# A change to a kernel

A Trainium2 kernel in Tile for eight cores. Each change is traced through the code before it is run; then its result is given, and at the end why.

## The inputs

From the reference program:

~~~python
kernel_name = 'mk_adaln_ffn_d2_seqx_r8_6ee376'
~~~

The reference program's inputs, by name, type and shape, before any split over the cores:

~~~text
x: bfloat16 [32, 128, 128]
fside_BxS_0: bfloat16 [32, 128]
cond_1024: bfloat16 [32, 128]
L0_cond_coeffs: bfloat16 [3, 3, 3]
L0_ffn_Wg: bfloat16 [128, 8]
L0_ffn_bg: bfloat16 [8]
L0_ffn_W1: bfloat16 [8, 128, 256]
L0_ffn_b1: bfloat16 [8, 256]
L0_ffn_W2: bfloat16 [8, 256, 128]
L0_ffn_b2: bfloat16 [8, 128]
L1_cond_Wx: bfloat16 [128, 128]
L1_cond_Wh: bfloat16 [128, 128]
L1_cond_b: bfloat16 [128]
L1_ffn_ln_scale: bfloat16 [128]
L1_ffn_ln_bias: bfloat16 [128]
L1_ffn_gate_w: bfloat16 [8, 128]
L1_ffn_Wg: bfloat16 [8, 128, 256]
L1_ffn_Wu: bfloat16 [8, 128, 256]
L1_ffn_Wd: bfloat16 [8, 256, 128]
L1_ffn_sWg: bfloat16 [128, 256]
L1_ffn_sWu: bfloat16 [128, 256]
L1_ffn_sWd: bfloat16 [256, 128]
~~~

## The kernel

This version passes the check below.

~~~python
import numpy as np
import ml_dtypes
from concourse import mybir
F32 = mybir.dt.float32
BF = mybir.dt.bfloat16
FP16 = mybir.dt.float16
AF = mybir.ActivationFunctionType
OP = mybir.AluOpType
AX = mybir.AxisListType
E = 8
D = 128
NB = 32
W = 2 * NB
SWEEPS = 5
POOL_E = (4, 5)
def input_shard_spec():
    b = ("core_a", "core_b", "hbm")
    return {
        "x": (b, None, None),
        "fside_BxS_0": (b, None),
        "cond_1024": (b, None),
    }
def _bc(ap, n):
    return ap.unsqueeze(len(ap.shape)).to_broadcast(list(ap.shape) + [n])
def _top2_gates(nc, pool, pre, lg, inv_t, eps, gt, w):
    v = nc.vector
    t3 = lambda n: pool.tile([128, 2, E], F32, name=pre + n)
    t2 = lambda n: pool.tile([128, 2], F32, name=pre + n)
    z, s2, rd = t2("z"), t2("s2"), t2("rd")
    mx, d, th, sel, den, ex, es = (t3(n) for n in "mx d th sel den ex es".split())
    for r in range(2):
        v.max(out=mx[:, r, :], in_=lg[:, r, :])
    yield
    w.tensor_tensor(d[:], lg, _bc(mx[:, :, 0], E), OP.subtract)
    yield
    v.tensor_tensor(sel[:], lg, _bc(mx[:, :, 1], E), OP.is_ge)
    yield
    nc.scalar.activation(th[:], d[:], AF.Tanh, scale=0.5 * inv_t)
    yield
    w.tensor_scalar(den[:], th[:], -1.0, 1.0, OP.mult, OP.add)
    v.reciprocal(den[:], den[:])
    yield
    w.tensor_scalar(ex[:], th[:], 1.0, None, OP.add)
    w.tensor_tensor(ex[:], ex[:], den[:], OP.mult)
    yield
    w.tensor_tensor(es[:], ex[:], sel[:], OP.mult)
    yield
    v.tensor_reduce(z[:], ex[:], AX.X, OP.add)
    v.tensor_reduce(s2[:], es[:], AX.X, OP.add)
    yield
    v.scalar_tensor_tensor(rd[:], z[:], float(eps), s2[:], OP.mult, OP.add)
    v.reciprocal(rd[:], rd[:])
    yield
    w.tensor_tensor(gt, es[:], _bc(rd[:], E), OP.mult)
    yield
def kernel(tc, ins, outs):
    nc = tc.nc
    out = outs[0]
    v, s, pe, g = nc.vector, nc.scalar, nc.tensor, nc.gpsimd
    const_np = np.zeros((128, 140), np.float32)
    const_np[:, :128] = np.eye(128)
    for n in range(4):
        for a in range(3):
            for b in range(3):
                r = n * 9 + a * 3 + b
                const_np[r, 128:132] = (a >= 1, a == 0, a == 2, a != 2)
                const_np[r, 132:136] = (b >= 1, b == 0, b == 2, b != 2)
                const_np[r, 136 + n] = 1
    const_d = nc.inline_tensor(const_np.astype(ml_dtypes.bfloat16), "constbf")
    with tc.sbuf_pool(name="const", bufs=1) as cp, tc.sbuf_pool(name="work", bufs=1) as wp, \
            tc.sbuf_pool(name="rot", bufs=3) as rp, tc.psum_pool(name="ps", bufs=1) as pp:
        def A(shape=(128, 512), dt=F32, name="pA"):
            return pp.tile(list(shape), dt, name=name, tag="A", bufs=5)
        s.preload_act_table(AF.Gelu)
        f, c = ins["fside_BxS_0"], ins["cond_1024"]
        FC = [cp.tile([36, 128], BF, name=f"FC{i}") for i in range(2)]
        nc.sync.dma_start(out=FC[1][:], in_=c[:, :].unsqueeze(1).to_broadcast([4, 9, 128]))
        CT = cp.tile([128, 140], BF, name="CT")
        nc.scalar.dma_start(out=CT[:], in_=const_d[:])
        nc.sync.dma_start(out=FC[0][:], in_=f[:, :].unsqueeze(1).to_broadcast([4, 9, 128]))
        I = CT[:, 0:128]
        mk = CT[0:36, 128:140]
        cf = cp.tile([36, 3], BF, name="cf")
        nc.gpsimd.dma_start(
            out=cf[:], in_=ins["L0_cond_coeffs"][:, :, :].rearrange("a b c -> (a b) c").unsqueeze(0).to_broadcast([4, 9, 3])
        )
        X = []
        for h in range(2):
            xt = cp.tile([128, 2, D], BF, name=f"X{h}")
            nc.scalar.dma_start(
                out=xt[:], in_=ins["x"][2 * h:2 * h + 2, :, :].flatten().rearrange("(p r d) -> p r d", p=128, r=2)
            )
            X.append(xt)
        W1 = cp.tile([128, E, 256], BF, name="W1")
        W2 = cp.tile([128, E, 2, D], BF, name="W2")
        w1v = ins["L0_ffn_W1"][:, :, :].rearrange("e d h -> d e h")
        w2v = ins["L0_ffn_W2"][:, :, :].rearrange("e (p c) d -> p e c d", c=2)
        b1r = cp.tile([8, 256], BF, name="b1r")
        b2r = cp.tile([8, D], BF, name="b2r")
        nc.sync.dma_start(out=b1r[:], in_=ins["L0_ffn_b1"][:, :])
        nc.sync.dma_start(out=W1[:, 0:4, :], in_=w1v[:, 0:4, :])
        nc.sync.dma_start(out=W2[:, 0:4], in_=w2v[:, 0:4])
        Wx = cp.tile([128, 128], BF, name="Wx")
        Wh = cp.tile([128, 128], BF, name="Wh")
        nc.sync.dma_start(out=Wx[:], in_=ins["L1_cond_Wx"][:, :])
        nc.sync.dma_start(out=Wh[:], in_=ins["L1_cond_Wh"][:, :])
        nc.sync.dma_start(out=W1[:, 4:8, :], in_=w1v[:, 4:8, :])
        nc.sync.dma_start(out=W2[:, 4:8], in_=w2v[:, 4:8])
        nc.sync.dma_start(out=b2r[:], in_=ins["L0_ffn_b2"][:, :])
        Wg0 = cp.tile([128, E], BF, name="Wg0")
        nc.gpsimd.dma_start(out=Wg0[:], in_=ins["L0_ffn_Wg"][:, :])
        dz = cp.tile([128, 512], BF, name="dz")
        v.memset(dz[:], 0.0)
        bgp = cp.tile([128, 2, E], BF, name="bgp")
        v.memset(bgp[:], 0.0)
        nc.gpsimd.dma_start(out=bgp[0:1, :, :], in_=ins["L0_ffn_bg"][:].unsqueeze(0).to_broadcast([2, E]).unsqueeze(0))
        gwr = cp.tile([8, 128], BF, name="gwr")
        nc.gpsimd.dma_start(out=gwr[:], in_=ins["L1_ffn_gate_w"][:, :])
        lnr = cp.tile([2, 128], BF, name="lnr")
        nc.gpsimd.dma_start(out=lnr[0:1, :], in_=ins["L1_ffn_ln_scale"][:].unsqueeze(0))
        nc.gpsimd.dma_start(out=lnr[1:2, :], in_=ins["L1_ffn_ln_bias"][:].unsqueeze(0))
        bpad = cp.tile([128, 128], BF, name="bpad")
        v.memset(bpad[:], 0.0)
        nc.gpsimd.dma_start(out=bpad[0:1, :], in_=ins["L1_cond_b"][:].unsqueeze(0))
        hc4 = cp.tile([4, 128], BF, name="hc4")
        nc.gpsimd.dma_start(out=hc4[:], in_=c[:, :])
        Wg = cp.tile([128, 9, 256], BF, name="Wg")
        Wu = cp.tile([128, 9, 256], BF, name="Wu")
        Wd = cp.tile([128, 9, 2, D], BF, name="Wd")
        nc.gpsimd.dma_start(out=Wg[:, 8, :], in_=ins["L1_ffn_sWg"][:, :])
        nc.gpsimd.dma_start(out=Wu[:, 8, :], in_=ins["L1_ffn_sWu"][:, :])
        nc.gpsimd.dma_start(out=Wd[:, 8], in_=ins["L1_ffn_sWd"][:, :].rearrange("(p c) d -> p c d", c=2))
        nc.gpsimd.dma_start(out=Wg[:, 0:8, :], in_=ins["L1_ffn_Wg"][:, :, :].rearrange("e d h -> d e h"))
        nc.gpsimd.dma_start(out=Wu[:, 0:8, :], in_=ins["L1_ffn_Wu"][:, :, :].rearrange("e d h -> d e h"))
        nc.gpsimd.dma_start(out=Wd[:, 0:8], in_=ins["L1_ffn_Wd"][:, :, :].rearrange("e (p c) d -> p e c d", c=2))
        e0 = cp.tile([128, 128], BF, name="e0")
        v.memset(e0[:], 0.0)
        v.memset(e0[0:1, :], 1.0)
        ones16 = cp.tile([128, 256], BF, name="ones16")
        v.memset(ones16[:], 1.0)
        one1 = cp.tile([128, 1], FP16, name="one1")
        v.memset(one1[:], 1.0)
        mh = cp.tile([128, 2], F32, name="mh")
        g.memset(mh[:], -0.5)
        m128 = cp.tile([128, 128], F32, name="m128")
        g.memset(m128[:], 1.0 / 128)
        F36 = cp.tile([36, 3, 128], BF, name="F36")
        G36 = cp.tile([36, 2, 256], BF, name="G36")
        b1T = cp.tile([128, 2, 8], F32, name="b1T")
        h0T = cp.tile([128, 4], FP16, name="h0T")
        class Half:
            pass
        a, b = Half(), Half()
        for h, z in enumerate((a, b)):
            z.h = h
            z.xT = cp.tile([128, 256], BF, name=f"xT{h}")
            z.dW = cp.tile([128, 256], BF, name=f"dW{h}")
            z.gt0 = cp.tile([128, 2, E], F32, name=f"gtA{h}")
            z.gt1 = cp.tile([128, 2, E], F32, name=f"gtB{h}")
            z.yT = cp.tile([128, 256], BF, name=f"yT{h}")
            z.xp = cp.tile([128, 256], FP16, name=f"xp{h}")
            z.H = cp.tile([128, 256], FP16, name=f"H{h}")
            z.ends = [cp.tile([128, 2, NB + 1], FP16, name=f"end{h}{i}") for i in range(2)]
            z.mine = cp.tile([128, 2, D], BF, name=f"mine{h}")
            z.oes = {}
        y1 = [wp.tile([36, 128], BF, name=f"y1{i}") for i in range(2)]
        y2 = [wp.tile([36, 128], BF, name=f"y2{i}") for i in range(2)]
        def warm(n):
            wz = A(name="wz")
            for _ in range(n):
                pe.matmul(wz[:], dz[:, 0:128], dz[:], start=True, stop=True)
        def powers():
            mf = wp.tile([36, 12], F32, name="mf")
            v.tensor_copy(mf[:], mk)
            s.activation(y1[0][:], FC[0][:], AF.Identity, scale=mf[:, 0:1], bias=mf[:, 1:2])
            s.activation(y2[0][:], FC[0][:], AF.Identity, scale=mf[:, 2:3], bias=mf[:, 3:4])
            v.tensor_scalar(y1[1][:], FC[1][:], mf[:, 4:5], mf[:, 5:6], OP.mult, OP.add)
            v.tensor_scalar(y2[1][:], FC[1][:], mf[:, 6:7], mf[:, 7:8], OP.mult, OP.add)
            gtab(0)
            gtab(1)
            for i in (2, 1, 0):
                v.scalar_tensor_tensor(F36[:, i, :], y1[0][:], cf[:, i:i + 1], y2[0][:], OP.mult, OP.mult)
        def gtab(n):
            gv = G36[:, n // 2].rearrange("p (c n q) -> p n c q", c=2, n=2)[:, n % 2]
            v.scalar_tensor_tensor(gv, y1[1][:].rearrange("p (q c) -> p c q", c=2), mk[:, 8 + n:9 + n],
                                   y2[1][:].rearrange("p (q c) -> p c q", c=2), OP.mult, OP.mult)
        def transp(z):
            wps = A((128, 256), BF, name="wps")
            for r in range(2):
                pe.transpose(wps[:, r * 128:(r + 1) * 128], X[z.h][:, r, :], I)
            s.copy(z.xT[:], wps[:])
        def cond(z):
            h = z.h
            P01 = pp.tile([128, 2, 256], F32, name="P01", tag="r", bufs=2)
            P2 = A((128, 256), name="P2") if h == 0 else pp.tile([128, 512], F32, name="P2", tag="r", bufs=2)[:, 0:256]
            for i in (2, 1, 0):
                pe.matmul(P2[:] if i == 2 else P01[:, i, :], F36[:, i, :], G36[:, h, :], start=True, stop=True)
            yield
            ta = wp.tile([128, 256], F32, name=f"ta{h}")
            v.tensor_tensor(ta[:], z.xT[:], P2[:], OP.mult)
            yield
            v.tensor_tensor(ta[:], ta[:], P01[:, 1, :], OP.add)
            yield
            v.tensor_tensor(ta[:], ta[:], z.xT[:], OP.mult)
            yield
            v.tensor_tensor(z.dW[:], ta[:], P01[:, 0, :], OP.add)
            yield
        def router0(z):
            h = z.h
            lp = A((128, 2, E), name="lp")
            pe.matmul(lp[:].rearrange("p r e -> p (r e)"), e0[:], bgp[:].rearrange("p r e -> p (r e)"), start=True,
                      stop=False, skip_group_check=True)
            for r in range(2):
                pe.matmul(lp[:, r, :], z.dW[:, r * 128:(r + 1) * 128], Wg0[:], start=False, stop=r == 1,
                          skip_group_check=True)
            lg = wp.tile([128, 2, E], F32, name=f"lg{h}")
            v.tensor_copy(lg[:], lp[:])
            yield
            yield from _top2_gates(nc, wp, f"a{h}", lg[:], 1.0 / 5.0, 1e-9, z.gt0[:], v)
            z.gb = wp.tile([128, 2, E], BF, name=f"gb0{h}")
            v.tensor_copy(z.gb[:], z.gt0[:])
            yield
        def gates_t(z):
            gTp = A((8, 256), name="gTp")
            for r in range(2):
                pe.matmul(gTp[:, r * 128:(r + 1) * 128], z.gb[:, r, :], I, start=True, stop=True)
            z.gT = wp.tile([8, 256], BF, name=f"gT{z.h}")
            v.tensor_copy(z.gT[:], gTp[:])
        def up0(z, e):
            z.u = A((128, 2, 256), name="u")
            z.hh = rp.tile([128, 2, 256], BF, name="h0", tag="h0")
            for cc in range(2):
                pe.matmul(z.u[:, cc, :], W1[:, e, cc::2], z.dW[:], start=True, stop=True)
        def gelu0(z, e, cc):
            s.activation(z.hh[:, cc, :], z.u[:, cc, :], AF.Gelu, bias=b1T[:, cc, e:e + 1])
        def down0(z, e, hh):
            if e % 2 == 0:
                z.oe = A((128, 2, 2, D), name="oe")
                z.oes[e] = z.oe
            for r in range(2):
                for cc in range(2):
                    pe.matmul(z.oe[:, e % 2, r, :], hh[:, cc, r * 128:(r + 1) * 128], W2[:, e, cc, :],
                              start=cc == 0, stop=cc == 1)
        def prod0(z, e, k=None):
            if k != 1:
                z.pr = rp.tile([128, 2, 2, D], BF, name="pr", tag="pr")
            if k is None:
                gv_ = z.gt0[:, :, e:e + 2].rearrange("p r e -> p e r")
                v.tensor_tensor(z.pr[:], z.oes[e][:], _bc(gv_, D), OP.mult)
            else:
                v.tensor_tensor(z.pr[:, k], z.oe[:, k], _bc(z.gt0[:, :, e + k], D), OP.mult)
        def accum0(z, pr, e, ks=(0, 1)):
            for k in ks:
                for r in range(2):
                    pe.matmul(z.yp[:, r * 128:(r + 1) * 128], pr[:, k, r, :], I, start=e + k + r == 0, stop=False,
                              skip_group_check=True)
        def experts0(z):
            z.yp = pp.tile([128, 256], F32, name="yp", tag="acc", bufs=1)
            up0(z, 0)
            cur = (z.u, z.hh)
            yield
            pend, prev = {}, None
            for e in range(E):
                z.u, z.hh = cur
                gelu0(z, e, 0)
                yield
                gelu0(z, e, 1)
                if e + 1 < E:
                    up0(z, e + 1)
                    nxt = (z.u, z.hh)
                if e:
                    down0(z, e - 1, prev)
                if e == 5:
                    gates_t(z)
                    accum0(z, pend.pop(0), 0)
                for p in ({2: (0,), 4: (2,), 6: (4,)}, {4: (0, 2), 6: (4,)})[z.h].get(e, ()):
                    prod0(z, p)
                    pend[p] = z.pr
                if e == 6:
                    accum0(z, pend.pop(2), 2)
                    pe.matmul(z.yp[:], b2r[:], z.gT[:], start=False, stop=False, skip_group_check=True)
                    z.ps = sweep_bank(z, False)
                prev = cur[1]
                cur = nxt
                if e == E - 1:
                    prod0(z, 6, 0)
                    accum0(z, pend.pop(4), 4)
                    z.tail = prev
                yield
        def tail0(z):
            down0(z, E - 1, z.tail)
            prod0(z, 6, 1)
            yield
            accum0(z, z.pr, 6, (0,))
            xp = A((128, 256), name="xp")
            pe.matmul(xp[:], Wx[:], z.xT[:], start=True, stop=False)
            pe.matmul(xp[:], bpad[:], ones16[:], start=False, stop=False)
            yield
            accum0(z, z.pr, 6, (1,))
            v.tensor_copy(z.yT[:], z.yp[:])
            yield
            yv = classes(z.yT)
            for ch in range(2):
                pe.matmul(z.ps[:, 2 * ch:2 * ch + 2], Wx[:], yv[:, ch], start=False, stop=False, skip_group_check=True)
            yield
            pe.matmul(xp[:], Wx[:], z.yT[:], start=False, stop=True)
            v.tensor_scalar(z.xp[:], xp[:], 60000.0, -60000.0, OP.min, OP.max)
            yield
        def classes(tile_):
            return tile_[:].rearrange("p (c n q ch) -> p ch c n q", c=2, n=2, ch=2)
        def step_bank():
            return pp.tile([128, 8, 2, NB], F32, name="step", tag="r", bufs=2)
        def sweep_bank(z, stop, ps=None):
            ps = step_bank() if ps is None else ps
            xv = classes(z.xT)
            for ch in range(2):
                pe.matmul(ps[:, 2 * ch:2 * ch + 2], Wx[:], xv[:, ch], start=ch == 0, stop=False, skip_group_check=True)
            pe.matmul(ps[:, 0:4], bpad[:], ones16[:], start=False, stop=stop, skip_group_check=True)
            return ps
        def cls(ap, k):
            return ap.rearrange("p (c n q ch) -> p c ch n q", c=2, n=2, ch=2)[:, k % 2, k // 2]
        def steps(z, ps, prev, last, end):
            for k in range(4):
                if prev is not None:
                    pe.matmul(ps[:, k], Wh[:], prev, start=False, stop=True, skip_group_check=True)
                if last:
                    dst = cls(z.H[:], k)
                elif k == 3:
                    dst = end[:, :, 1:1 + NB]
                else:
                    st = rp.tile([128, 2, NB], FP16, name="st", tag=f"st{z.h}")
                    dst = st[:]
                s.activation(dst, ps[:, k], AF.Tanh)
                prev = dst
                yield
        def guess(z):
            for i in range(2):
                g.tensor_copy(z.ends[i][:, :, 0:1], h0T[:, 2 * z.h:2 * z.h + 2].unsqueeze(2))
            yield from steps(z, sweep_bank(z, True, A((128, 8, 2, NB), name="gs")), None, False, z.ends[1])
        def rnn(z):
            for w in range(SWEEPS):
                if w == 0:
                    ps = z.ps
                else:
                    ps = step_bank()
                    xv = classes(z.xp)
                    for ch in range(2):
                        pe.matmul(ps[:, 2 * ch:2 * ch + 2], I, xv[:, ch], start=ch == 0, stop=False,
                                  skip_group_check=True)
                yield from steps(z, ps, z.ends[(w + 1) % 2][:, :, 0:NB], w == SWEEPS - 1, z.ends[w % 2])
        def consts1():
            cps = pp.tile([128, 512], F32, name="cps", tag="r", bufs=2)
            gwp, lnp, mean_p, cb_p = cps[:, 0:8], cps[:, 8:10], cps[:, 16:24], cps[:, 24:32]
            pe.matmul(gwp, gwr[:], I[0:8, 0:8], start=True, stop=True)
            pe.matmul(lnp, lnr[:], I[0:2, 0:2], start=True, stop=True)
            gw = cp.tile([128, 8], F32, name="gw")
            v.tensor_copy(gw[:], gwp)
            ln = cp.tile([128, 2], F32, name="ln")
            v.tensor_copy(ln[:], lnp)
            gs = cp.tile([128, 8], F32, name="gs")
            v.tensor_scalar(gs[:], gw[:], ln[:, 0:1], None, OP.mult)
            lnb = cp.tile([128, 128], F32, name="lnb")
            v.tensor_copy(lnb[:], ln[:, 1:2].to_broadcast([128, 128]))
            yield
            pe.matmul(mean_p, m128[:], gs[:], start=True, stop=True)
            pe.matmul(cb_p, lnb[:], gw[:], start=True, stop=True)
            gc = cp.tile([128, 8], F32, name="gc")
            v.tensor_tensor(gc[:], gs[:], mean_p, OP.subtract)
            v.tensor_copy(Rt[:, 0:8], gc[:])
            v.tensor_tensor(Rt[:, 9:17], gc[:], Rt[:, 0:8], OP.subtract)
            v.memset(Rt[:, 8:9], 1.0)
            v.tensor_copy(cb[:], cb_p)
            yield
        Rt = cp.tile([128, 17], BF, name="Rt")
        cb = cp.tile([128, 8], F32, name="cb")
        def router1(z):
            h = z.h
            hsq = wp.tile([128, 256], FP16, name=f"hsq{h}")
            v.tensor_tensor(hsq[:], z.H[:], z.H[:], OP.mult)
            yield
            rl = A((128, 2, 10), name="rl")
            for r in range(2):
                cs = slice(r * 128, (r + 1) * 128)
                pe.matmul(rl[:, r, 0:9], z.H[:, cs], Rt[:, 0:9], start=r == 0, stop=False, skip_group_check=True)
                pe.matmul(rl[:, r, 0:8], z.H[:, cs], Rt[:, 9:17], start=False, stop=False, skip_group_check=True)
                pe.matmul(rl[:, r, 9:10], hsq[:, cs], one1[:], start=False, stop=r == 1, skip_group_check=True)
            yield
            rs = wp.tile([128, 2, 10], F32, name=f"rs{h}")
            s.copy(rs[:], rl[:])
            mu2 = wp.tile([128, 2], F32, name=f"mu2{h}")
            g.tensor_tensor(mu2[:], rs[:, :, 8], rs[:, :, 8], OP.mult)
            g.tensor_scalar(mu2[:], mu2[:], -1.0 / 128, None, OP.mult)
            var = wp.tile([128, 2], F32, name=f"var{h}")
            g.tensor_tensor(var[:], rs[:, :, 9], mu2[:], OP.add)
            g.tensor_scalar(var[:], var[:], 1.0 / 128, 1e-5, OP.mult, OP.add)
            v.tensor_scalar(var[:], var[:], 1e-5, None, OP.max)
            rstd = wp.tile([128, 2], F32, name=f"rstd{h}")
            g.tensor_tensor(rstd[:], var[:], mh[:], OP.pow)
            lg = wp.tile([128, 2, E], F32, name=f"lgb{h}")
            g.tensor_tensor(lg[:], rs[:, :, 0:8], _bc(rstd[:], E), OP.mult)
            g.tensor_tensor(lg[:], lg[:], cb[:].unsqueeze(1).to_broadcast([128, 2, E]), OP.add)
            yield
            yield from _top2_gates(nc, wp, f"b{h}", lg[:], 1.0, 1e-5, z.gt1[:], g)
        ORDERS = [[8] + list(range(8)), list(range(8)) + [8]]
        def g1(z, e):
            z.gp = A((128, 2, 256), name="gp")
            for cc in range(2):
                pe.matmul(z.gp[:, cc, :], Wg[:, e, cc::2], z.H[:], start=True, stop=True)
        def u1(z, e):
            z.up = A((128, 2, 256), name="up")
            for cc in range(2):
                pe.matmul(z.up[:, cc, :], Wu[:, e, cc::2], z.H[:], start=True, stop=True)
        def experts1(z, rt):
            nxt = lambda n: [next(rt, None) for _ in range(n)]
            oe, pend, ts, wait = None, [], {}, []
            ORDER = ORDERS[z.h]
            n = len(ORDER)
            def acc():
                if z.acc is None:
                    z.acc = pp.tile([128, 2, D], F32, name="acc", tag="acc", bufs=1)
                    for r in range(2):
                        pe.matmul(z.acc[:, r, :], z.yT[:, r * 128:(r + 1) * 128], I, start=r == 0, stop=False,
                                  skip_group_check=True)
                return z.acc
            def accum(last):
                p = pend.pop(0)
                accf = acc()[:].rearrange("p r d -> p (r d)")
                for k in range(2):
                    pe.matmul(accf, I, p[:, k].rearrange("p r d -> p (r d)"), start=False, stop=last and k == 1,
                              skip_group_check=True)
            def prods():
                while wait:
                    pe_, po = wait.pop(0)
                    p = rp.tile([128, 2, 2, D], BF, name="pr1", tag="pr")
                    gv_ = z.gt1[:, :, pe_ - 1:pe_ + 1].rearrange("p r e -> p e r")
                    v.tensor_tensor(p[:], po[:], _bc(gv_, D), OP.mult)
                    pend.append(p)
            def down(j):
                nonlocal oe
                e, t = ORDER[j], ts.pop(j)
                if e == 8:
                    for r in range(2):
                        for cc in range(2):
                            pe.matmul(acc()[:, r, :], t[:, cc, r * 128:(r + 1) * 128], Wd[:, e, cc, :],
                                      start=False, stop=j == n - 1 and r + cc == 2, skip_group_check=True)
                    return
                if e % 2 == 0:
                    oe = A((128, 2, 2, D), name="oe1") if z.h == 0 else \
                        pp.tile([128, 2, 2, D], F32, name="oe1", tag="r", bufs=2)
                for r in range(2):
                    for cc in range(2):
                        pe.matmul(oe[:, e % 2, r, :], t[:, cc, r * 128:(r + 1) * 128], Wd[:, e, cc, :],
                                  start=cc == 0, stop=cc == 1)
                if e % 2 == 1:
                    wait.append((e, oe))
            done = 0
            z.acc = None
            next(rt)
            g1(z, ORDER[0])
            yield
            u1(z, ORDER[0])
            next(rt)
            yield
            next(rt)
            for i in range(n):
                e = ORDER[i]
                gp, up = z.gp, z.up
                sg = rp.tile([128, 2, 256], BF, name="sg", tag="sg")
                ts[i] = rp.tile([128, 2, 256], BF, name="t1", tag="t1", bufs=4)
                s.activation(sg[:], gp[:], AF.Silu)
                if i + 1 < n:
                    g1(z, ORDER[i + 1])
                nxt((0, 0, 1, 2, 1)[i] if i < 5 else 0)
                yield
                if e in POOL_E:
                    us = rp.tile([128, 2, 256], BF, name="us", tag="us")
                    s.copy(us[:], up[:])
                    g.tensor_tensor(ts[i][:], sg[:], us[:], OP.mult)
                else:
                    v.tensor_tensor(ts[i][:], sg[:], up[:], OP.mult)
                nxt((0, 0, 2, 1, 9)[i] if i < 5 else 0)
                if len(pend) > 1:
                    accum(False)
                lag = 2 if i and ORDER[i - 1] in POOL_E else 1
                while done <= i - lag:
                    down(done)
                    done += 1
                if i >= 4:
                    prods()
                if i + 1 < n:
                    u1(z, ORDER[i + 1])
                yield
            if ORDER[-1] == 8:
                prods()
                while pend:
                    accum(False)
                while done < n:
                    down(done)
                    done += 1
            else:
                while done < n:
                    down(done)
                    done += 1
                prods()
                yield
                while pend:
                    accum(len(pend) == 1)
            v.tensor_tensor(z.mine[:], z.acc[:], X[z.h][:], OP.add)
            yield
        def ship(z):
            h = z.h
            every = cp.tile([128, 8, 256], BF, name=f"every{h}")
            with tc.collective(replica_groups=[list(range(8))], shared_outs=[every[:]], sems=1) as cc_:
                (recv,) = cc_.sems
                cc_.remote_dma_broadcast_einops(every[:], z.mine[:].rearrange("p r d -> p (r d)"), remote_sem=recv,
                                                repeat="R p f -> S p R f")
                cc_.wait_inc(recv, 16, acquire=[every[:]])
            ov = out[:, :, :].rearrange("(R h n) t d -> h R (n t d)", R=8, h=2)[h].rearrange("R (p f) -> p R f", p=128)
            nc.sync.dma_start(out=ov, in_=every[:])
        def step(gen, n=1):
            ok = True
            for _ in range(n):
                ok = next(gen, 0) is None
            return ok
        def drain(*gens):
            gens = list(gens)
            while gens:
                gens = [q for q in gens if step(q)]
        ET = mybir.EngineType
        with tc.manual_schedule(engines={ET.PE, ET.Activation, ET.DVE}):
            warm(8)
            powers()
            transp(a)
            gtab(2)
            b1p = A((128, 2, 8), name="b1p")
            for cc in range(2):
                pe.matmul(b1p[:, cc, :], b1r[:, cc::2], I[0:8, 0:8], start=True, stop=True)
            transp(b)
            warm(1)
            ca = cond(a)
            step(ca)
            warm(4)
            cb_ = cond(b)
            step(ca, 1)
            gtab(3)
            drain(ca)
            v.tensor_copy(b1T[:], b1p[:])
            l0a, l0b = experts0(a), experts0(b)
            rt = router0(a)
            step(l0a, 2)
            step(rt, 1)
            step(l0a, 2)
            step(cb_)
            step(rt, 3)
            step(l0a, 1)
            step(cb_)
            drain(rt)
            h0p = A((128, 4), name="h0p")
            pe.matmul(h0p[:], hc4[:], I[0:4, 0:4], start=True, stop=True)
            v.tensor_scalar(h0T[:], h0p[:], 60000.0, -60000.0, OP.min, OP.max)
            step(l0a, 2)
            cs = consts1()
            step(cs)
            step(cb_, 1)
            step(l0a, 1)
            ga, gb = guess(a), guess(b)
            while step(ga):
                step(l0a)
                step(cb_)
            drain(cb_)
            rtb = router0(b)
            step(l0a, 2)
            step(cs)
            step(l0a, 2)
            step(l0b, 1)
            drain(l0a)
            ta, tb = tail0(a), tail0(b)
            ra, rb = rnn(a), rnn(b)
            step(ta)
            step(l0b, 1)
            step(ta)
            step(l0b, 1)
            step(ta)
            step(rtb, 1)
            step(l0b, 1)
            step(ta)
            step(ra)
            step(ta)
            step(l0b, 1)
            step(rtb, 1)
            step(ra)
            step(l0b, 1)
            step(rtb, 1)
            n = 0
            while step(ra):
                step(rtb, 4)
                if not step(l0b):
                    break
                n += 1
                if n in (2, 4, 5, 7):
                    step(gb)
            s.preload_act_table(AF.Silu)
            while step(tb):
                step(ra)
            while step(ra):
                warm(1)
                step(rb)
            l1a = experts1(a, router1(a))
            while step(l1a):
                if not step(rb):
                    break
            drain(rb)
            l1b = experts1(b, router1(b))
            step(l1b)
            while step(l1a):
                step(l1b, 2)
            step(l1b, 4)
            ship(a)
            drain(l1b)
            ship(b)
~~~

## The check

Each version is built for the chip and then run in the instruction-level simulator with its race detector on. The run must end, and the outputs must be finite and agree with the reference within bounds. A version can fail by a data race, a semaphore race, a deadlock, NaN or inf, wrong values, a read of memory that it has not written, or a refusal by the build. The simulator fills memory that was never written with NaN and refuses most reads of bytes that still belong to an earlier tile. Tile gives a tile its slot at its first write; tiles of one tag take their slots in the order in which the code first writes them, while other ready work may be reordered; a deadlock over slots is found when the kernel is built.

## Change 1, to the kernel above

~~~diff
--- before.py
+++ after.py
@@ -12,6 +12,7 @@
 NB = 32
 W = 2 * NB
 SWEEPS = 5
+TOL = 2.0 ** -9
 POOL_E = (4, 5)
 def input_shard_spec():
     b = ("core_a", "core_b", "hbm")
@@ -348,6 +349,63 @@
                         pe.matmul(ps[:, 2 * ch:2 * ch + 2], I, xv[:, ch], start=ch == 0, stop=False,
                                   skip_group_check=True)
                 yield from steps(z, ps, z.ends[(w + 1) % 2][:, :, 0:NB], w == SWEEPS - 1, z.ends[w % 2])
+        def verify(z):
+            d = wp.tile([128, 2, NB - 1], F32, name=f"vd{z.h}")
+            v.tensor_tensor(d[:], cls(z.H[:], 3)[:, :, 0:NB - 1], z.ends[SWEEPS % 2][:, :, 1:NB], OP.subtract)
+            v.tensor_scalar(d[:], d[:], 0.0, TOL, OP.abs_max, OP.is_le)
+            yield
+            cn = wp.tile([128, 1], F32, name=f"vc{z.h}")
+            v.tensor_reduce(cn[:], d[:].rearrange("p n q -> p (n q)"), AX.X, OP.add)
+            yield
+            vp = A((1, 1), name="vp")
+            pe.matmul(vp[:], cn[:], m128[:, 0:1], start=True, stop=True)
+            z.bad = wp.tile([1, 1], mybir.dt.int32, name=f"bad{z.h}")
+            v.tensor_scalar(z.bad[:], vp[:], 2.0 * (NB - 1), None, OP.not_equal)
+            yield
+        def redo(z):
+            flag = nc.values_load(z.bad[:], min_val=0, max_val=1)
+            B1 = lambda shape, name: pp.tile(shape, F32, name=name, tag="r", bufs=2)
+            with tc.If(flag != 0):
+                st = z.ends[SWEEPS % 2]
+                with tc.For_i(0, NB, 1):
+                    ps = B1([128, 8, 2, NB], "fs")
+                    xv = classes(z.xp)
+                    for ch in range(2):
+                        pe.matmul(ps[:, 2 * ch:2 * ch + 2], I, xv[:, ch], start=ch == 0, stop=False,
+                                  skip_group_check=True)
+                    prev = st[:, :, 0:NB]
+                    for k in range(4):
+                        pe.matmul(ps[:, k], Wh[:], prev, start=False, stop=True, skip_group_check=True)
+                        prev = cls(z.H[:], k)
+                        s.activation(prev, ps[:, k], AF.Tanh)
+                    v.tensor_copy(st[:, :, 1:1 + NB], prev)
+                drain(router1(z, lambda: B1([128, 2, 10], "frl")))
+                sa = wp.tile([128, 2, D], F32, name=f"fa{z.h}")
+                yb = B1([128, 2, D], "fy")
+                for r in range(2):
+                    pe.matmul(yb[:, r, :], z.yT[:, r * 128:(r + 1) * 128], I, start=True, stop=True)
+                v.tensor_tensor(sa[:], yb[:], X[z.h][:], OP.add)
+                fg = wp.tile([128, 2, 256], BF, name=f"fg{z.h}")
+                ft = wp.tile([128, 2, 256], BF, name=f"ft{z.h}")
+                for e in range(9):
+                    gp, up = B1([128, 2, 256], "fgp"), B1([128, 2, 256], "fup")
+                    for cc in range(2):
+                        pe.matmul(gp[:, cc, :], Wg[:, e, cc::2], z.H[:], start=True, stop=True)
+                        pe.matmul(up[:, cc, :], Wu[:, e, cc::2], z.H[:], start=True, stop=True)
+                    s.activation(fg[:], gp[:], AF.Silu)
+                    v.tensor_tensor(ft[:], fg[:], up[:], OP.mult)
+                    po = B1([128, 2, D], "fo")
+                    for r in range(2):
+                        for cc in range(2):
+                            pe.matmul(po[:, r, :], ft[:, cc, r * 128:(r + 1) * 128], Wd[:, e, cc, :],
+                                      start=cc == 0, stop=cc == 1)
+                    for r in range(2):
+                        if e == 8:
+                            v.tensor_tensor(sa[:, r, :], sa[:, r, :], po[:, r, :], OP.add)
+                        else:
+                            v.scalar_tensor_tensor(sa[:, r, :], po[:, r, :], z.gt1[:, r, e:e + 1], sa[:, r, :],
+                                                   OP.mult, OP.add)
+                v.tensor_copy(z.mine[:], sa[:])
         def consts1():
             cps = pp.tile([128, 512], F32, name="cps", tag="r", bufs=2)
             gwp, lnp, mean_p, cb_p = cps[:, 0:8], cps[:, 8:10], cps[:, 16:24], cps[:, 24:32]
@@ -373,12 +431,12 @@
             yield
         Rt = cp.tile([128, 17], BF, name="Rt")
         cb = cp.tile([128, 8], F32, name="cb")
-        def router1(z):
+        def router1(z, bank=None):
             h = z.h
             hsq = wp.tile([128, 256], FP16, name=f"hsq{h}")
             v.tensor_tensor(hsq[:], z.H[:], z.H[:], OP.mult)
             yield
-            rl = A((128, 2, 10), name="rl")
+            rl = A((128, 2, 10), name="rl") if bank is None else bank()
             for r in range(2):
                 cs = slice(r * 128, (r + 1) * 128)
                 pe.matmul(rl[:, r, 0:9], z.H[:, cs], Rt[:, 0:9], start=r == 0, stop=False, skip_group_check=True)
@@ -615,6 +673,10 @@
             while step(l1a):
                 step(l1b, 2)
             step(l1b, 4)
+            drain(verify(a))
+            redo(a)
             ship(a)
             drain(l1b)
+            drain(verify(b))
+            redo(b)
             ship(b)
~~~

### Trace

1. The diff, hunk by hunk.
 - `TOL = 2.0 ** -9` is a new constant.
 - `verify(z)` adds `vd`, `vc`, `bad` in SBUF pool `work` (bufs=1) and one PSUM tile `vp` under tag "A" (5 slots).
 - `redo(z)` adds `values_load`, a `tc.If`, a `For_i` of 32 trips, and PSUM tiles `fs`, `frl`, `fy`, `fgp`, `fup`, `fo`, all under tag "r" with `bufs=2`. Its SBUF tiles are `fa`, `fg`, `ft`. It rewrites `z.H`, `z.ends[1]`, `z.gt1`, `z.mine`.
 - `router1` gains `bank`, which replaces the "A" tile `rl` when given.
 - The schedule calls `verify(a)`, `redo(a)` before `ship(a)`, with `drain(l1b)` still to come. It calls `verify(b)`, `redo(b)` after `drain(l1b)`.

2. Does `verify` compare the right pair? The last sweep, w=4, reads `z.ends[(4+1) % 2]` = `ends[1]`, and w=3 wrote `ends[3 % 2]` = `ends[1]`. `SWEEPS % 2` = 1, so it is the same tile. Its column q+1 is the state used to start chunk q+1, and `cls(z.H[:], 3)` column q is the end of chunk q. Columns 0..30 stand against 1..31, with shapes [128, 2, 31] on both sides. All were written by ScalarE earlier. The pairing holds.

3. Is the count exact? Each flag is 0 or 1, and a partition sums to at most 62. The matmul of `cn` [128,1] with `m128[:, 0:1]` gives [1,1]. With every flag set it sums 128 values of 62/128 = 0.484375, which is exact, so the result is 62.0, equal to `2.0 * (NB - 1)`. `bad` then becomes 0, otherwise 1, inside `min_val=0, max_val=1`. Both matmul operands are F32 in SBUF and the output is in PSUM. VectorE reads `vp` as its only PSUM input, within the one-PSUM-input rule stated in the Trainium skill's page "PSUM — Partial Sum Buffer". Nothing illegal turns up here.

4. Has `vp` a slot? That needs the state of `l1b` when `verify(a)` is issued, so its steps are counted.
 - `l0b` yields 1 + 16 = 17 times. It has had 6 steps before `while step(ra)`, so that loop makes 12 trips, the last finding `l0b` finished.
 - `ra` has 2 + 12 = 14 steps. `tail0` yields 5 times, so `ra` reaches 19. In the next loop the 20th step is true and `rb` gets 1 step; the 21st is false.
 - In `while step(l1a)`, `rb` goes from 1 to 20 in 19 trips, and trip 20 breaks. `l1a` has had 20 steps.

5. `experts1` yields 2 + 18 = 20 times by the end of its loop. For `a`, whose order ends in 7, there are two more, so 22. Then `step(l1b)` gives 1. `while step(l1a)` is true for steps 21 and 22, each giving `l1b` 2, so 5. Step 23 is false. `step(l1b, 4)` makes 9. Yields 1 and 2 precede the loop, 3 to 8 are i=0,1,2, and yield 9 is the first half of i=3.

6. The "A" tiles of `l1b` alive there: `up` for expert 3, from `u1(z, ORDER[3])` at i=2, and `gp` for expert 4, from `g1` at i=3. The `gp` of expert 3 has been read by its Silu. Two of five are held, so `vp` finds a slot. Is that also true of tag "r"?

7. For `b`, `ORDERS[1]` is 0..7 then 8. `down(0)` runs in the second half of i=1: lag is 1, `done <= 0`. There `e % 2 == 0` and `z.h` is 1, so `oe` is `pp.tile([128, 2, 2, D], F32, name="oe1", tag="r", bufs=2)`, written at once by matmuls. `down(1)` at i=2 fills the other half and does `wait.append((e, oe))`. The reader is `prods()`, first called under `if i >= 4`. At yield 9, i is 3, so `oe1` of experts 0 and 1 is written and not yet read. It holds one of the two "r" slots. Expert 2's `oe` comes in i=3's second half, not yet issued.

8. Could the reader be moved before the `If`? `prods` uses `v.tensor_tensor(p[:], po[:], ...)` on VectorE, which is in the engines of `manual_schedule`, and its code comes in `drain(l1b)`, after `redo(a)`. The `If` is scheduled as one unit, with nothing from outside interleaved. So the slot cannot be released until the whole `If` body has been laid out. The remaining slot must serve the body alone.

9. The body with one "r" slot.
 - `fs`: one tile per trip, written by matmuls, last read by the k=3 Tanh. One slot is enough, with `rb`'s own step banks finished.
 - `frl`: read by `s.copy(rs[:], rl[:])`, then free.
 - `fy`: read by the add into `sa`, then free.
 - e=0: `gp, up = B1(...), B1(...)`. In trip cc=0 the first matmul writes `gp` and takes the one slot. The second, `pe.matmul(up[:, cc, :], ...)`, is the first write of `up` and needs another. `gp` is not finished: its cc=1 matmul and `s.activation(fg[:], gp[:], AF.Silu)` come later on PE and ScalarE. The other slot is `oe1`, whose reader lies behind the `If`.

 So `up` waits for `gp` or `oe1`; `gp` waits for PE to get past `up`; `oe1` waits for the end of the `If`. The cycle closes. It does not depend on the runtime flag, since the slots are assigned when the kernel is built, with the body present whether taken or not.

10. Remaining places. `redo(b)` comes after `drain(l1b)`, with both "r" slots free, so `fgp` and `fup` fit, and `fo` takes `fgp`'s slot after Silu. The second `router1(a)` reuses bufs=1 tags whose first tiles were all read by the time `l1a` ended. `po` is the only PSUM input of `scalar_tensor_tensor`. How `values_load` and `tc.If` behave inside `manual_schedule` is not shown by the lines printed.

11. Weighing: the values and operands traced hold, and "A" has room. The certain fault is the slot cycle on tag "r" at `fup` in `redo(a)`, with `oe1` of `l1b` still unread. It occurs on every order the schedule allows. The forecast is a deadlock found by the build.

Verdict before the run: it deadlocks (chance of passing: 7 in 100).

### Result

The version deadlocked.

~~~text
concourse.bass_interp.DeadlockException: Deadlock detected!
Tile fs_1099 (needed by I-1086, BassTileConditionalBlock from kernel.py::368) is waiting for a slot of tag 'r' of pool 'ps' (bufs=2); only 1 of that tag's slots is held (by oe1_1018), but this control-flow block can't start until as many are free as its body uses.
If the tiles on a line above must be live at the same time, raise bufs= for their tag or give some of them another tag.
Core 0, ins I-1306, InstRemoteDMABroadcastHostgenTriggerAnt from kernel.py::573 deadlocked waiting for instruction I-1301, InstTensorCopy from kernel.py::408 to complete in instruction I-1306
Core 0, ins I-1307, InstRemoteWaitInc from kernel.py::575 deadlocked waiting for instruction I-1306, InstRemoteDMABroadcastHostgenTriggerAnt from kernel.py::573 to complete in instruction I-1307
Core 0, ins I-1308, InstDMACopy from kernel.py::577 deadlocked waiting for instruction I-1307, InstRemoteWaitInc from kernel.py::575 to complete in instruction I-1308
Core 0, ins I-1309, InstTensorTensor from kernel.py::538 deadlocked waiting for instruction I-1086, BassTileConditionalBlock from kernel.py::368 to start in instruction I-1309
Core 0, ins I-1313, InstMatmult from kernel.py::510 deadlocked waiting for instruction I-1295, InstMatmult from kernel.py::400 to start in instruction I-1313
Core 0, ins I-1313, InstMatmult from kernel.py::510 deadlocked waiting for instruction I-1086, BassTileConditionalBlock from kernel.py::368 to start in instruction I-1313
Core 0, ins I-1314, InstMatmult from kernel.py::510 deadlocked waiting for instruction I-1295, InstMatmult from kernel.py::400 to start in instruction I-1314
Core 0, ins I-1314, InstMatmult from kernel.py::510 deadlocked waiting for instruction I-1313, InstMatmult from kernel.py::510 to start in instruction I-1314
Core 0, ins I-1315, InstMatmult from concourse/ker
~~~

## Trying a fix

Steps 7 to 9 found it: `oe1_1018` holds one of tag 'r''s `bufs=2` slots, so block I-1086, which first needs `fs_1099`, cannot start; its reader I-1309 waits for that block. Both slots must be free first, so `drain(l1b)` moves before `verify(a)`; PSUM has no spare bank.

~~~diff
--- before.py
+++ after.py
@@ -674,8 +674,8 @@
                 step(l1b, 2)
             step(l1b, 4)
+            drain(l1b)
             drain(verify(a))
             redo(a)
             ship(a)
-            drain(l1b)
             drain(verify(b))
             redo(b)
~~~

With `drain(l1b)` first, every `oe1` has been read by `prods()` before the block, so both slots of tag 'r' can be free, and the body never holds more than `gp` and `up` or one of them beside `po`. The patch adds no tile and no byte. What remains is what the deadlock hid: `values_load` and the loop under `manual_schedule`, and `ship(a)` in flight beside the second block. The slot cure looks firm, the rest less so. Chance of passing: 77 in 100.

The patched version stopped with an error in the simulator.

~~~text
concourse.bass_interp.WorkerFailure: Worker process crashed during simulation: 1 (exit code 1), 2 (exit code 1), 3 (exit code 1), 4 (exit code 1), 5 (exit code 1), 6 (exit code 1), 7 (exit code 1), 8 (exit code 1)
Worker 1 raised NotImplementedError: DVE TensorScalarPtr wait:S[DVE_88]>=129 out=[dt.float32@vd0_1174_set:[[62, 128], [1, 62]]] in=[dt.float32@vd0_1174_set:[[62, 128], [1, 62]], 0, 0.001953125] op0=AluOpType.abs_max reverse0=False op1=AluOpType.is_le reverse1=False apply_transpose=False is_tensor_scalar_addr=False is_scalar_tensor_tensor=False is_tensor_tensor_scan=False negate_second_output=False  update:S[DVE_88]++1 layer=timed_kernel: abs_max has no VectorE implementation on trn2 (neuron-cc rejects it); use GpSimd
(The other workers' errors are in this exception's `raised`, and on stderr.)
~~~

### A second try, on top of the first

The first try's cause was right: the slot deadlock is gone, the build ends, and the simulator now reaches a fault that it hid. Worker 1 stops at a VectorE TensorScalarPtr on `vd0_1174_set`, with immediates 0 and 0.001953125, which is `TOL`: the line `v.tensor_scalar(d[:], d[:], 0.0, TOL, OP.abs_max, OP.is_le)` that change 1 added in `verify`. VectorE has no `abs_max` on trn2. A repair must supply the test of the magnitude without that operation. Squaring `d` with `OP.mult` and comparing with `TOL * TOL`, which is 2 to the power -18, gives the same flags and stays on the engine that `manual_schedule` orders. Both halves call `verify`, and no other printed line uses `abs_max`.

~~~diff
--- before.py
+++ after.py
@@ -353,5 +353,6 @@
             d = wp.tile([128, 2, NB - 1], F32, name=f"vd{z.h}")
             v.tensor_tensor(d[:], cls(z.H[:], 3)[:, :, 0:NB - 1], z.ends[SWEEPS % 2][:, :, 1:NB], OP.subtract)
-            v.tensor_scalar(d[:], d[:], 0.0, TOL, OP.abs_max, OP.is_le)
+            v.tensor_tensor(d[:], d[:], d[:], OP.mult)
+            v.tensor_scalar(d[:], d[:], TOL * TOL, None, OP.is_le)
             yield
             cn = wp.tile([128, 1], F32, name=f"vc{z.h}")
~~~

A product of a tile with itself already runs on VectorE in `router1`, and the next float32 above 2 to the power -9 squares to a value above the bound, so the flags keep their meaning and the count of 62 stands. Not yet run are `is_le`, `not_equal` into int32, the flag's load and the conditional block beside the collectives. The build has accepted all of them, which leaves mainly a race or a simulator refusal to fear. Chance of passing: 77 in 100.

The patched version passed the check.

The pass confirms both repairs together for the simulator; it does not show whether the conditional body ran, nor was the patched version run on a chip. The first try errs in "its reader I-1309": line 538 is the product `v.tensor_tensor(ts[i][:], sg[:], up[:], OP.mult)`, which precedes `prods()` on VectorE. The slot fault is cured with more order than needed: `ship(a)` loses its overlap with the rest of `l1b`. By count, moving `step(l1b, 4)` behind `redo(a)` would do, untested.

## Why change 1 failed

The deciding rule comes from the message of the build: a control-flow block that first writes all its tiles of a tag itself, as here, starts only when as many slots of that tag are free as its body uses. The body of `redo` uses both slots of tag "r", with `gp` and `up` among its tiles. The passing kernel also writes `oe1` under "r" for `l1b`, but no block stands there between the writer and its reader, so the reader always gets its turn.

The second fault is independent of the slots and was hidden by them. By the simulator's message, `abs_max` has no VectorE implementation on trn2. The build with the first try accepted the line, and the refusal came only when the instruction was simulated. The kernel before the change had no such operation. Multiplying `d` by itself and comparing with the square of `TOL` avoids it and keeps the test.

On a chip. The build stops while the instructions are being ordered, so no program exists and nothing reaches a chip.

The trace in hindsight. The forecast of a deadlock was right. Steps 5, 7 and 8 decided it: 9 steps of `l1b`, `oe1` written, its reader behind the `If`; these recount correctly.

Step 8 is false in "The remaining slot must serve the body alone": the block does not start with one slot free when its body uses two. Step 9 follows it with "`up` waits for `gp` or `oe1`"; the message has `fs` waiting at the start of the block, so step 11's "at `fup`" is false too. The pair `fgp` and `fup` in step 9 still shows that the body needs two.

Step 3 missed the second fault. It checked the count, the dtypes and the PSUM inputs, and closed with "Nothing illegal turns up here", without asking whether VectorE offers `OP.abs_max`. Step 11's "the values and operands traced hold" rests on that. The doubt left in step 10 about `values_load` and `tc.If` is settled for the check: the patched version, with both inside `manual_schedule`, passes.

To carry over. When a `tc.If` is placed into a manually ordered schedule, count the tiles of each shared tag still unread at that point: a block that first writes all its tiles of the tag itself, as here, starts only if as many slots are free as its body uses, and a reader coded after it on an engine kept in program order cannot free one. Check also that each new operation exists on the engine it is given to, since a deadlock in the build hides what the simulator would refuse.
